# A change to a kernel

A Trainium2 kernel in Tile for eight cores. Each change is traced through the code before it is run; then its result is given, and at the end why.

## The inputs

From the reference program:

~~~python
kernel_name = 'mk_prb_d1_jaxref_r8_ab3586'
~~~

The reference program's inputs, by name, type and shape, before any split over the cores:

~~~text
L0_attn_input_seq_embs: bfloat16 [1, 2048, 256]
L0_attn_Wq: bfloat16 [256, 256]
L0_attn_Wk: bfloat16 [256, 256]
L0_attn_Wv: bfloat16 [256, 256]
L0_ffn_w_ln1: bfloat16 [256]
L0_ffn_wq: bfloat16 [256, 256]
L0_ffn_bq: bfloat16 [256]
L0_ffn_wk: bfloat16 [256, 256]
L0_ffn_bk: bfloat16 [256]
L0_ffn_wv: bfloat16 [256, 256]
L0_ffn_bv: bfloat16 [256]
L0_ffn_wo: bfloat16 [256, 256]
L0_ffn_w_ln2: bfloat16 [256]
L0_ffn_w_router: bfloat16 [256, 8]
L0_ffn_w_gate_e: bfloat16 [8, 256, 176]
L0_ffn_w_up_e: bfloat16 [8, 256, 176]
L0_ffn_w_down_e: bfloat16 [8, 176, 256]
L0_ffn_w_sh_gate: bfloat16 [256, 704]
L0_ffn_w_sh_up: bfloat16 [256, 704]
L0_ffn_w_sh_down: bfloat16 [704, 256]
L0_ffn_w_sh_eg: bfloat16 [256, 1]
~~~

## The kernel

This version passes the check below.

~~~python
import contextlib
import numpy as np
import ml_dtypes
import concourse.bass as bass
from concourse.kernels.custom_comms.mesh import tile_mesh_allgather_device
from concourse import mybir
F32 = mybir.dt.float32
BF = mybir.dt.bfloat16
FH = mybir.dt.float16
I32 = mybir.dt.int32
A = mybir.AluOpType
ACT = mybir.ActivationFunctionType
AX = mybir.AxisListType
ET = mybir.EngineType
RG = [list(range(8))]
EB = 82.0
L_LO, L_HI = 1.5e-34, 1e37
def input_shard_spec():
    return {}
def _consts():
    inv = 1.0 / 1000000.0 ** (np.arange(0, 16, 2, dtype=np.float64) / 16)
    ang = np.arange(2048, dtype=np.float64)[:, None] * inv[None, :]
    ang = np.concatenate([ang, ang], 1)
    cos, sin = np.cos(ang), np.sin(ang)
    sgn = np.where(np.arange(16) < 8, -1.0, 1.0)[None, :]
    rt = np.concatenate([cos * 0.25, sin * sgn * 0.25, cos, sin * sgn], 1)
    mA = np.zeros((16, 16))
    for dp in range(16):
        for h in range(16):
            if h < 15 - dp:
                mA[dp, h] = -30000.0
    sel9 = np.zeros((9, 17 * 128))
    for c in range(2112):
        sel9[min(c // 176, 8), c] = 1
    ks = np.zeros((128, 132))
    ks[0, [0, 64]] = 1.0
    ks[1, [32, 96]] = 1.0
    ks[:, 128] = 1.002 / 2
    ks[:, 129] = 1.0
    ks[[0, 32, 64, 96], 129] = 0.0
    ks[0:2, 0:128] *= 1.006 / 4
    return dict(
        ks=np.concatenate([np.eye(128), ks], 1).astype(np.float32),
        rt=rt.astype(np.float16),
        ident=np.eye(128).astype(np.float16),
        identb=np.eye(128).astype(ml_dtypes.bfloat16),
        mA=np.tile(mA.reshape(1, 256), (128, 1)).astype(np.float16),
        sel9=sel9.astype(np.float16),
    )
def kernel(tc, ins, outs):
    nc = tc.nc
    out = outs[0]
    I = {k.replace("L0_ffn_", "").replace("L0_attn_", "a_"): v[tuple([slice(None)] * len(v.shape))] for k, v in ins.items()}
    x = I["a_input_seq_embs"]
    C = {k: nc.inline_tensor(v, name="cst_" + k) for k, v in _consts().items()}
    V, S, G, T, SP = nc.vector, nc.scalar, nc.gpsimd, nc.tensor, nc.sync
    with contextlib.ExitStack() as st:
        st.enter_context(tc.block(schedule_with_timeline_sim=True))
        sb = st.enter_context(tc.sbuf_pool(name="sb", bufs=1))
        wk = st.enter_context(tc.sbuf_pool(name="wk", bufs=2))
        pp = st.enter_context(tc.sbuf_pool(name="pp", bufs=6))
        ps_s = st.enter_context(tc.psum_pool(name="ps_s", bufs=3))
        ps_a = st.enter_context(tc.psum_pool(name="ps_a", bufs=1))
        ps_m = st.enter_context(tc.psum_pool(name="ps_m", bufs=1))
        def t_(shape, dt, name, pool=sb, **k):
            return pool.tile(shape, dt, name=name, **k)
        def psm(dt=F32, n=512):
            return ps_m.tile([128, n], dt, name="m", tag="m")
        def pss(dt=F32, n=512):
            return ps_s.tile([128, 2, n], dt, name="s", tag="s")
        avb = ps_a.tile([128, 512], F32, name="avb")
        av = avb[:, 0:256]
        pid = SP.partition_id()
        xo = t_([128, 2, 256], BF, "xo")
        rt = t_([128, 2, 64], FH, "rt")
        xv = x[0].rearrange("(t n) c -> n t c", t=2)
        SP.dma_start(out=xo[:], in_=xv[bass.ds(pid * 128, 128)])
        rv = C["rt"][:, :].rearrange("(t n) c -> n t c", t=2)
        SP.dma_start(out=rt[:], in_=rv[bass.ds(pid * 128, 128)])
        wst = t_([128, 2, 768], BF, "wst")
        bia = t_([128, 512], BF, "bia")
        def ldw(i, n):
            S.dma_start(out=wst[:, :, 256 * i:256 * i + 256], in_=I[n].rearrange("(t p) c -> p t c", p=128))
        idt = t_([128, 128], FH, "idt")
        S.dma_start(out=idt[:], in_=C["ident"][:, :])
        identh = idt[:]
        wln1 = t_([128, 2], BF, "wln1")
        S.dma_start(out=wln1[:], in_=I["w_ln1"].rearrange("(t p) -> p t", p=128))
        ldw(0, "wq")
        ldw(1, "wk")
        ldw(2, "wv")
        mskA = t_([128, 256], FH, "mskA")
        maskA = mskA[:]
        kst = t_([128, 260], F32, "kst")
        identf, ksel, ksel1 = kst[:, 0:128], kst[0:2, 128:256], kst[:, 257:258]
        S.dma_start(out=kst[:], in_=C["ks"][:, :])
        for i, n in enumerate(["bq", "bk"]):
            SP.dma_start(out=bia[:, 256 * i:256 * i + 256], in_=I[n].unsqueeze(0).to_broadcast([128, 256]))
        identb = t_([128, 128], BF, "identb")
        SP.dma_start(out=identb[:], in_=C["identb"][:, :])
        wA = t_([128, 3, 2, 256], BF, "wA")
        for i, n in enumerate(["a_Wq", "a_Wk", "a_Wv"]):
            SP.dma_start(out=wA[:, i, :, :], in_=I[n].rearrange("(t p) c -> p t c", p=128))
        SP.dma_start(out=mskA[:], in_=C["mA"][:, :])
        wo = t_([128, 2, 256], BF, "wo")
        SP.dma_start(out=wo[:], in_=I["wo"].rearrange("(s p) c -> p s c", p=128))
        wln2 = t_([128, 2], BF, "wln2")
        SP.dma_start(out=wln2[:], in_=I["w_ln2"].rearrange("(t p) -> p t", p=128))
        wr = t_([128, 2, 9], BF, "wr")
        SP.dma_start(out=wr[:, :, 0:8], in_=I["w_router"].rearrange("(t p) e -> p t e", p=128))
        SP.dma_start(out=wr[:, :, 8:9], in_=I["w_sh_eg"].rearrange("(t p) e -> p t e", p=128))
        wrh = t_([128, 2, 9], BF, "wrh")
        G.tensor_scalar(wrh[:], wr[:], 0.5, None, A.mult)
        bvT = t_([128, 2], BF, "bvT")
        SP.dma_start(out=bvT[:], in_=I["bv"].rearrange("(t p) -> p t", p=128))
        sel9 = t_([9, 17 * 128], FH, "sel9")
        SP.dma_start(out=sel9[:], in_=C["sel9"][:, :])
        qa = [t_([128, 1024], FH, f"qa{t}") for t in range(2)]
        ka = [t_([128, 1024], FH, f"ka{t}") for t in range(2)]
        qf = [t_([128, 1024], FH, f"qf{t}") for t in range(2)]
        vext = [t_([128, 8, 64], BF, f"vext{t}") for t in range(2)]
        vsend = [t_([128, 8, 2, 32], BF, f"vsend{t}") for t in range(2)]
        qkp = [t_([128, 8, 2, 2, 32], FH, f"qkp{t}") for t in range(2)]
        eb = t_([128, 1], F32, "eb")
        for t in range(2):
            V.memset(qkp[t][:], 0.0)
            V.memset(qkp[t][:, :, 1, :, 0:1], -1.0)
            G.memset(vsend[t][:, :, :, 16:32], 0.0)
            G.memset(vsend[t][:, :, :, 16:17], 1.0)
        kbm = [t_([2, 16], F32, f"kbm{t}") for t in range(2)]
        kmat = [t_([128, 8], F32, f"kmat{t}") for t in range(2)]
        kpad = t_([128, 2, 272], FH, "kpad")
        vpad = t_([128, 2, 272], FH, "vpad")
        G.memset(kpad[:], 0.0)
        G.memset(vpad[:], 0.0)
        def rsqrt(y, v, shape, pool):
            V.tensor_scalar(y.bitcast(I32), v.bitcast(I32), -0.5, 1597463007.0, A.mult, A.add)
            a = pool.tile(shape, F32, name="rsa", tag="rsa")
            for _ in range(2):
                V.tensor_tensor(out=a[:], in0=v, in1=y, op=A.mult)
                V.scalar_tensor_tensor(out=a[:], in0=a[:], scalar=-0.5, in1=y, op0=A.mult, op1=A.mult)
                V.scalar_tensor_tensor(out=y, in0=a[:], scalar=1.5, in1=y, op0=A.add, op1=A.mult)
        pwr = t_([128, 1], F32, "pwr")
        G.memset(pwr[:], -0.5)
        s6 = t_([128, 2, 6], F32, "s6")
        mv = t_([128, 2, 2], F32, "mv")
        xc = t_([128, 2, 256], FH, "xc")
        vs = t_([128, 2, 2], F32, "vs")
        sd = t_([128, 2, 2], F32, "sd")
        rr = t_([128, 2, 2], F32, "rr")
        for t in range(2):
            V.bn_stats(s6[:, t, :], xo[:, t, :])
            V.bn_aggr(mv[:, t, :], s6[:, t, :])
            V.tensor_scalar(xc[:, t, :], xo[:, t, :], mv[:, t, 0:1], None, A.subtract)
            V.tensor_scalar(vs[:, t, 0:1], mv[:, t, 1:2], 1.0 + 1e-6, 1e-11, A.mult, A.add)
            V.tensor_scalar(vs[:, t, 1:2], mv[:, t, 1:2], 1e-5, None, A.add)
            S.activation(sd[:, t, :], vs[:, t, :], ACT.Sqrt)
            V.reciprocal(rr[:, t, :], sd[:, t, :])
        w1f = t_([128, 2], F32, "w1f")
        V.tensor_copy(w1f[:], wln1[:])
        w2f = t_([128, 2], F32, "w2f")
        G.tensor_copy(w2f[:], wln2[:])
        hT = t_([128, 2, 2, 128], FH, "hT")
        def project(t):
            pt = pss(FH, 1024)
            for kt in range(2):
                T.transpose(pt[:, kt, 0:128], xc[:, t, 128 * kt:128 * kt + 128], identh)
            for kt in range(2):
                V.tensor_scalar(hT[:, t, kt, :], pt[:, kt, 0:128], w1f[:, kt:kt + 1], None, A.mult)
            pj = pss()
            for x_ in (1, 0):
                for kt in range(2):
                    T.matmul(pj[:, x_, 0:256], lhsT=hT[:, t, kt, :], rhs=wst[:, kt, 256 * x_:256 * x_ + 256],
                             start=kt == 0, stop=kt == 1)
            pv = psm()
            for kt in range(2):
                T.matmul(pv[:, 0:256], lhsT=hT[:, t, kt, :], rhs=wst[:, kt, 512:768], start=kt == 0, stop=kt == 1)
            qk = wk.tile([128, 2, 16, 16], FH, name="qk")
            rtv = rt[:, t, :].rearrange("p (x s e) -> p x s e", x=2, s=2)
            t1 = wk.tile([128, 2, 16, 16], FH, name="t1")
            t2 = wk.tile([128, 2, 16, 16], FH, name="t2")
            sqs = wk.tile([128, 2, 16, 16], F32, name="sqs")
            n2 = wk.tile([128, 2, 16], F32, name="n2")
            for x_ in (1, 0):
                V.scalar_tensor_tensor(out=qk[:, x_].rearrange("p h d -> p (h d)"), in0=pj[:, x_, 0:256], scalar=rr[:, t, 0:1],
                                       in1=bia[:, 256 * x_:256 * x_ + 256], op0=A.mult, op1=A.add)
                S.activation(sqs[:, x_].rearrange("p h d -> p (h d)"), qk[:, x_].rearrange("p h d -> p (h d)"), ACT.Square)
                for hf in range(2):
                    (V, G)[x_].tensor_tensor(out=t2[:, x_, :, 8 * hf:8 * hf + 8], in0=qk[:, x_, :, 8 - 8 * hf:16 - 8 * hf],
                                             in1=rtv[:, x_, 1, 8 * hf:8 * hf + 8].unsqueeze(1).to_broadcast([128, 16, 8]),
                                             op=A.mult)
            V.tensor_tensor(out=t1[:], in0=qk[:], in1=rtv[:, :, 0, :].unsqueeze(2).to_broadcast([128, 2, 16, 16]), op=A.mult)
            kn = wk.tile([128, 16], F32, name="kn")
            qn = qkp[t][:, :, 0, :, 0]
            if t == 0:
                V.tensor_reduce(n2[:, 1, :], sqs[:, 1], axis=AX.X, op=A.add)
                S.activation(kn[:], n2[:, 1, :], ACT.Sqrt)
                V.tensor_reduce(n2[:, 0, :], sqs[:, 0], axis=AX.X, op=A.add)
                S.activation(qn, n2[:, 0, :].rearrange("p (s e) -> p s e", e=2), ACT.Sqrt)
            else:
                for x_ in (1, 0):
                    V.tensor_reduce(n2[:, x_, :], sqs[:, x_], axis=AX.X, op=A.add)
                ny = wk.tile([128, 2, 16], F32, name="ny")
                G.tensor_scalar(ny[:].bitcast(I32), n2[:].bitcast(I32), 0.5, 532487669.0, A.mult, A.add)
                nr = wk.tile([128, 2, 16], F32, name="nr")
                V.reciprocal(nr[:], ny[:])
                G.tensor_tensor(out=nr[:], in0=n2[:], in1=nr[:], op=A.mult)
                G.tensor_tensor(out=ny[:], in0=ny[:], in1=nr[:], op=A.add)
                G.tensor_scalar(kn[:], ny[:, 1, :], 0.5, None, A.mult)
                G.tensor_scalar(qn, ny[:, 0, :].rearrange("p (s e) -> p s e", e=2), 0.5, None, A.mult)
            S.activation(vsend[t][:, :, :, 0:16], pv[:, 0:256].rearrange("p (s h d) -> p s h d", s=8, h=2), ACT.Copy,
                         scale=rr[:, t, 0:1])
            if t == 0:
                warm = t_([128, 1], F32, "warm")
                S.activation(warm[:], n2[:, 0, 0:1], ACT.Exp, scale=0.0)
                V.tensor_scalar(eb[:], warm[:], EB, None, A.mult)
            for x_ in range(2):
                V.tensor_tensor(out=qkp[t][:, :, x_, :, 1:17],
                                in0=t1[:, x_].rearrange("p (s e) d -> p s e d", e=2),
                                in1=t2[:, x_].rearrange("p (s e) d -> p s e d", e=2), op=A.add)
            yield
            kT = pss()[:, 0, :]
            T.transpose(kT[0:16, 0:128], kn[:], identf)
            kmx = wk.tile([16, 1], F32, name="kmx")
            V.tensor_reduce(kmx[:], kT[0:16, 0:128], axis=AX.X, op=A.max)
            pq = psm(FH, 1024)
            for i in range(8):
                T.transpose(pq[:, 128 * i:128 * i + 128], qkp[t][:, i].rearrange("p x e d -> p (x e d)"), identh)
            qkT = t_([128, 8, 128], FH, f"qkT{t}")
            S.activation(qkT[:, 0:4, :].rearrange("p i n -> p (i n)"), pq[:, 0:512], ACT.Copy)
            V.tensor_copy(qkT[:, 4:8, :].rearrange("p i n -> p (i n)"), pq[:, 512:1024])
            with tc.collective(replica_groups=RG, shared_outs=[kbm[t][:, 0:8], qa[t][0:64, :], ka[t][0:64, :], vext[t][:]],
                               sems=3) as cc:
                s0, s1, s2 = cc.sems
                n0 = cc.remote_dma_broadcast_einops(kbm[t][:, 0:8].rearrange("e (r n) -> e r n", n=1), kmx[:], remote_sem=s0,
                                                    rearrange="R (S e) n -> S e R n")
                n = 0
                for x_ in range(2):
                    n += cc.remote_dma_broadcast_einops((qa, ka)[x_][t][0:64, :].rearrange("p (r n) -> p r n", r=8),
                                                        qkT[64 * x_:64 * x_ + 64], remote_sem=s1, rearrange="R p S n -> S p R n")
                n2_ = cc.remote_dma_broadcast_einops(vext[t][:], vsend[t][:].rearrange("p s h f -> p s (h f)"),
                                                     remote_sem=s2, rearrange="R p S f -> S p R f")
                cc.wait_inc(s0, n0, acquire=[kbm[t][:, 0:8]])
                cc.wait_inc(s1, n, acquire=[qa[t][0:64, :], ka[t][0:64, :]])
                cc.wait_inc(s2, n2_, acquire=[vext[t][:]])
            yield
        def shifts(t):
            V.tensor_tensor_scan(kbm[t][:, 8:16], kbm[t][:, 0:8], kbm[t][:, 0:8], kbm[0][:, 15:16] if t else 0.0, A.max, A.max)
            pk = pss()[:, 0, :]
            T.matmul(pk[:, 0:8], lhsT=ksel, rhs=kbm[t][:, 8:16], start=True, stop=True)
            S.activation(kmat[t][:], pk[:, 0:8], ACT.Identity, bias=ksel1)
        wg = t_([128, 2, 2112], BF, "wg")
        wu = t_([128, 2, 2112], BF, "wu")
        wd = t_([128, 17, 256], BF, "wd")
        def load_experts(part):
            def gate(*regions):
                if part:
                    for r_ in regions:
                        G.tensor_copy(r_, vext[part - 1][0:r_.shape[0], 0, 0:1])
            def routed(w, n, kt):
                gate(w[:, kt, 0:1])
                SP.dma_start(out=w[:, kt, 0:1408].rearrange("p (e i) -> p e i", e=8),
                             in_=I[n][:, 128 * kt:128 * kt + 128, :].rearrange("e p i -> p e i"))
            def shared(w, n):
                gate(w[:, 0, 1408:1409])
                SP.dma_start(out=w[:, :, 1408:2112], in_=I[n].rearrange("(t p) i -> p t i", p=128))
            if part == 0:
                routed(wg, "w_gate_e", 0)
                shared(wg, "w_sh_gate")
            elif part == 1:
                routed(wg, "w_gate_e", 1)
                shared(wu, "w_sh_up")
            else:
                routed(wu, "w_up_e", 0)
                routed(wu, "w_up_e", 1)
                gate(wd[:, 0, 0:1], wd[:, 11, 0:1], wd[0:64, 16, 0:1])
                SP.dma_start(out=wd[:, 0:11, :], in_=I["w_down_e"].rearrange("e i h -> (e i) h").rearrange("(t p) h -> p t h", p=128))
                SP.dma_start(out=wd[:, 11:16, :], in_=I["w_sh_down"][0:640, :].rearrange("(t p) h -> p t h", p=128))
                SP.dma_start(out=wd[0:64, 16, :], in_=I["w_sh_down"][640:704, :])
        load_experts(0)
        def prep(c):
            t, lc = c // 2, 512 * (c % 2)
            for b in range(4 * (c % 2), 4 * (c % 2) + 4):
                o, i_, k_ = qf[t][0:64, 128 * b:128 * b + 128], qa[t][0:64, 128 * b:128 * b + 128], kmat[t][0:64, b:b + 1]
                if c == 0 and b < 2:
                    S.activation(o, i_, ACT.Copy, scale=k_)
                else:
                    V.tensor_scalar(o, i_, k_, None, A.mult)
            if c:
                SP.dma_start(out=qf[t][64:128, lc:lc + 512], in_=qf[t][0:64, lc:lc + 512])
            if c % 2 == 0:
                SP.dma_start(out=ka[t][64:128, :], in_=ka[t][0:64, :])
        pcap = t_([128, 128], BF, "pcap")
        G.memset(pcap[:], 3.0e38)
        G.affine_select(out=pcap[:], in_=pcap[:], pattern=[[1, 128]], compare_op=A.is_ge, fill=0.0, base=0,
                        channel_multiplier=-1)
        csend = [t_([128, 8, 2, 32], F32, f"csend{t}") for t in range(2)]
        crecv = [t_([128, 16, 32], F32, f"crecv{t}") for t in range(2)]
        ptiles = {}
        last_p = [None]
        def scores(c, kb, s=None, mask=False):
            t, lc = c // 2, 512 * (c % 2)
            w0 = max(0, kb - 4 * c) * 128
            s = pss() if s is None else s
            for h in range(2):
                g = 32 * (h + 2 * (kb % 2 if 4 * c + kb >= 8 else 0))
                m = mask and kb >= 4 * c
                for a, b in ((w0 + 128, 512), (w0, w0 + 128)) if m else ((w0, 512),):
                    if a < b:
                        T.matmul(s[:, h, a:b], lhsT=ka[kb // 8][g:g + 32, 128 * (kb % 8):128 * (kb % 8) + 128],
                                 rhs=qf[t][g:g + 32, lc + a:lc + b], start=True, stop=not (m and a == w0),
                                 tile_position=(g, 0))
                if m:
                    T.matmul(s[:, h, w0:w0 + 128], lhsT=cmask[:], rhs=identh, start=False, stop=True)
            return s
        def expo(c, kb, s, p=None):
            w0 = max(0, kb - 4 * c) * 128
            p = pp.tile([128, 2, 512], BF, name="p") if p is None else p
            S.activation(p[:, :, w0:512], s[:, :, w0:512], ACT.Exp, bias=eb[:])
            if kb >= 4 * c:
                V.tensor_tensor(out=p[:, :, w0:w0 + 128], in0=p[:, :, w0:w0 + 128],
                                in1=pcap[:].unsqueeze(1).to_broadcast([128, 2, 128]), op=A.min)
            ptiles[c, kb] = p
            last_p[0] = p
        def avm(c, kb):
            b0 = max(0, kb - 4 * c)
            p = ptiles.pop((c, kb))
            for h in range(2):
                for j in range(4):
                    T.matmul(av[32 * j:32 * j + 32, 128 * h + 32 * b0:128 * h + 128].rearrange("p (b i) -> p b i", i=32),
                             lhsT=vext[kb // 8][:, kb % 8, 32 * h:32 * h + 32],
                             rhs=p[:, h, :].rearrange("k (b j i) -> k j b i", j=4, i=32)[:, j, b0:, :],
                             start=kb == 0 and h == 0, stop=kb == 4 * c + 3 and h == 1, tile_position=(0, 32 * j))
            if kb == 4 * c + 3:
                for h in range(2):
                    V.transpose(csend[c // 2][:, 4 * (c % 2):4 * (c % 2) + 4, h, :],
                                av[:, 128 * h:128 * h + 128].rearrange("p (b e) -> p b e", e=32))
        def exchange(t):
            with tc.collective(replica_groups=RG, shared_outs=[crecv[t][:]], sems=1) as cc:
                (rs,) = cc.sems
                n = cc.remote_dma_broadcast_einops(crecv[t][:].rearrange("p (r h) f -> p r (h f)", h=2),
                                                   csend[t][:].rearrange("p s h f -> p s (h f)"),
                                                   remote_sem=rs, rearrange="R p S f -> S p R f")
                cc.wait_inc(rs, n, acquire=[crecv[t][:]])
        cmask = t_([128, 128], FH, "cmask")
        G.memset(cmask[:], 0.0)
        G.affine_select(out=cmask[:], in_=cmask[:], pattern=[[-1, 128]], compare_op=A.is_ge, fill=-60000.0, base=0,
                        channel_multiplier=1)
        onef = t_([128, 1], F32, "onef")
        G.memset(onef[:], 1.0)
        def guard():
            ge = t_([128, 2, 16], F32, "ge")
            for t in range(2):
                lv = csend[t][:].rearrange("p s h f -> p (s h) f")[:, :, 16]
                G.tensor_scalar(ge[:, t, :], lv, L_LO, None, A.is_ge)
                V.scalar_tensor_tensor(out=ge[:, t, :], in0=lv, scalar=L_HI, in1=ge[:, t, :], op0=A.is_le, op1=A.mult)
            okc = t_([128, 1], F32, "okc")
            V.tensor_reduce(okc[:], ge[:].rearrange("p t s -> p (t s)"), axis=AX.X, op=A.min)
            pc = psm()
            T.matmul(pc[0:1, 0:1], lhsT=okc[:], rhs=onef[:], start=True, stop=True)
            mine = t_([1, 1], F32, "mine")
            V.tensor_copy(mine[:], pc[0:1, 0:1])
            every = t_([1, 8], F32, "every")
            tile_mesh_allgather_device(tc, every[:].rearrange("p (r n) -> p r n", n=1), mine[:], "R p n -> S p R n",
                                       replica_groups=RG)
            low = t_([1, 1], F32, "low")
            V.tensor_reduce(low[:], every[:], axis=AX.X, op=A.min)
            flag = t_([1, 1], I32, "flag")
            V.tensor_scalar(flag[:], low[:], 127.5, None, A.is_lt)
            return flag
        def true_max():
            qz = [t_([64, 1024], FH, f"qz{t}") for t in range(2)]
            mt = t_([128, 16, 4, 32], FH, "mt")
            V.memset(mt[:], 0.0)
            V.memset(eb[:], 0.0)
            dup = t_([64, 128], FH, "dup")
            for i in range(2):
                V.tensor_copy(dup[:, 64 * i:64 * i + 64], idt[0:64, 0:64])
            for t in range(2):
                V.tensor_scalar(qz[t][:], qa[t][0:64, :], ksel1[0:64], None, A.mult)
            for b in range(16):
                t, q0 = b // 8, 128 * (b % 8)
                mm = wk.tile([128, 2, 4], F32, name="mm")
                for h in range(2):
                    for seg in range(b // 4 + 1):
                        nb = min(4, b + 1 - 4 * seg)
                        s = pss()
                        diag = 4 * seg + nb - 1 == b
                        T.matmul(s[:, 0, 0:128 * nb], lhsT=qz[t][32 * h:32 * h + 32, q0:q0 + 128],
                                 rhs=ka[seg // 2][32 * h:32 * h + 32, 512 * (seg % 2):512 * (seg % 2) + 128 * nb],
                                 start=True, stop=not diag, tile_position=(32 * h, 0))
                        if diag:
                            T.matmul(s[:, 0, 128 * nb - 128:128 * nb], lhsT=identh, rhs=cmask[:], start=False, stop=True)
                        V.tensor_reduce(mm[:, h, seg:seg + 1], s[:, 0, 0:128 * nb], axis=AX.X, op=A.max)
                    for g in (h, h + 2):
                        V.tensor_reduce(mt[:, b, g, 0:1], mm[:, h, 0:b // 4 + 1], axis=AX.X, op=A.max)
                s = pss()
                T.matmul(s[:, 0, 0:128], lhsT=dup[:], rhs=qz[t][:, q0:q0 + 128], start=True, stop=False)
                T.matmul(s[:, 0, 0:128], lhsT=mt[:, b, :, :].rearrange("p g e -> p (g e)"), rhs=identh, start=False, stop=True)
                V.tensor_copy(qf[t][:, q0:q0 + 128], s[:, 0, 0:128])
        def redo():
            true_max()
            for c, kb in units:
                expo(c, kb, scores(c, kb, mask=True))
                avm(c, kb)
            for t in range(2):
                exchange(t)
                for _ in tail(t, t == 1):
                    pass
        xn = t_([128, 2, 256], F32, "xn")
        xnb = t_([128, 2, 256], FH, "xnb")
        xnT = t_([128, 2, 2, 128], FH, "xnT")
        waT = t_([128, 2, 3, 256], BF, "waT")
        base = t_([128, 2, 256], F32, "base")
        bx = t_([128, 2, 256], F32, "bx")
        xnv = t_([128, 2, 256], F32, "xnv")
        bvr = t_([128, 2, 128], BF, "bvr")
        G.tensor_copy(bvr[:], bvT[:].unsqueeze(2).to_broadcast([128, 2, 128]))
        qA = [t_([128, 256], FH, f"qA{t}") for t in range(2)]
        def prepA():
            for t in range(2):
                V.tensor_scalar(xn[:, t, :], xo[:, t, :], mv[:, t, 0:1], rr[:, t, 1:2], A.subtract, A.mult)
                G.tensor_copy(xnb[:, t, :], xn[:, t, :])
            yield
            pw = pss(BF, 1024)
            for i in range(3):
                pwv = pw[:, i // 2, 512 * (i % 2):512 * (i % 2) + 512].rearrange("p (k o) -> p k o", k=2)
                for it in range(2):
                    for ot in range(2):
                        T.transpose(pwv[:, it, 128 * ot:128 * ot + 128], wA[:, i, ot, 128 * it:128 * it + 128], identb)
                S.activation(waT[:, :, i, :].rearrange("p k (d h) -> p k h d", d=16),
                             pwv.rearrange("p k (h d) -> p k h d", h=16), ACT.Copy)
            px = psm(FH, 1024)
            pxv = px[:, 0:512].rearrange("p (t k n) -> p t k n", t=2, k=2)
            for t in range(2):
                for kt in range(2):
                    T.transpose(pxv[:, t, kt, :], xnb[:, t, 128 * kt:128 * kt + 128], identh)
            V.tensor_copy(xnT[:], pxv)
            yield
            pa = pss()
            for i in range(3):
                o = pa[:, i // 2, 256 * (i % 2):256 * (i % 2) + 256]
                for it in range(2):
                    T.matmul(o, lhsT=xnT[:, 0, it, :], rhs=waT[:, it, i, :], start=it == 0, stop=it == 1)
                S.activation((qA[0][:], kpad[:, 0, 16:272], vpad[:, 0, 16:272])[i], o, ACT.Copy)
            yield
        def prepB():
            pb = psm()
            for kt in range(2):
                T.matmul(pb[:, 0:256], lhsT=bvr[:, kt, :], rhs=wo[:, kt, :], start=kt == 0, stop=kt == 1)
            V.tensor_tensor(out=xnv[:], in0=pb[:, 0:256].unsqueeze(1).to_broadcast([128, 2, 256]), in1=xn[:], op=A.add)
            yield
            for i in range(3):
                if i != 1:
                    pa = psm()
                o = pa[:, 256 * (i % 2):256 * (i % 2) + 256]
                for it in range(2):
                    T.matmul(o, lhsT=xnT[:, 1, it, :], rhs=waT[:, it, i, :], start=it == 0, stop=it == 1)
                V.tensor_copy((qA[1][:], kpad[:, 1, 16:272], vpad[:, 1, 16:272])[i], o)
                yield
        def win(tl, t, outer, inner, d0, nd):
            b = tl[:, t, :]
            return bass.AP(b.tensor, b.offset + 1 + d0 * outer, [b.ap[0], (outer, nd), (inner, 16), (1, 16)])
        def branchA(t, eng1, eng2):
            prod = t_([128, 16, 16, 16], FH, "prod", wk)
            hp = t_([128, 8, 16, 16], FH, "hp", wk)
            def products(mk, eng):
                for d0 in range(0, 16, 2):
                    eng.tensor_tensor(out=prod[:, d0:d0 + 2], in0=mk(d0)[0], in1=mk(d0)[1], op=A.mult)
                    if d0 >= 8 and d0 % 4 == 2:
                        V.tensor_tensor(out=hp[:, d0 - 10:d0 - 6], in0=prod[:, d0 - 10:d0 - 6], in1=prod[:, d0 - 2:d0 + 2], op=A.add)
                    if d0 % 4 == 2:
                        yield
            qv = qA[t][:].rearrange("p (d h) -> p d h", d=16)
            yield from products(lambda d0: (qv[:, d0:d0 + 2].unsqueeze(2).to_broadcast([128, 2, 16, 16]),
                                            win(kpad, t, 16, 1, d0, 2)), eng1)
            hf = hp[:].rearrange("p d a b -> p d (a b)")
            V.tensor_tensor(out=hf[:, 0:4], in0=hf[:, 0:4], in1=hf[:, 4:8], op=A.add)
            V.tensor_tensor(out=hf[:, 0:2], in0=hf[:, 0:2], in1=hf[:, 2:4], op=A.add)
            yield
            sA = wk.tile([128, 256], F32, name="sA")
            V.tensor_tensor(out=sA[:], in0=hf[:, 0], in1=hf[:, 1], op=A.add)
            V.tensor_tensor(out=sA[:], in0=sA[:], in1=maskA, op=A.add)
            mA = wk.tile([128, 16], F32, name="mA")
            pSv = sA[:].rearrange("p (e h) -> p e h", e=16)
            V.tensor_reduce(mA[:], pSv.rearrange("p e h -> p h e"), axis=AX.X, op=A.max)
            dA = wk.tile([128, 16, 16], F32, name="dA")
            V.tensor_tensor(out=dA[:], in0=pSv, in1=mA[:].unsqueeze(1).to_broadcast([128, 16, 16]), op=A.subtract)
            pA = wk.tile([128, 16, 16], FH, name="pA")
            if t:
                yield
            S.activation(pA[:], dA[:], ACT.Exp)
            yield
            lA = wk.tile([128, 16], F32, name="lA")
            V.tensor_reduce(lA[:], pA[:].rearrange("p e h -> p h e"), axis=AX.X, op=A.add)
            rA = wk.tile([128, 16], F32, name="rA")
            V.reciprocal(rA[:], lA[:])
            prod = t_([128, 16, 16, 16], FH, "prod", wk, tag="prod")
            hp = t_([128, 8, 16, 16], FH, "hp", wk, tag="hp")
            yield from products(lambda d0: (pA[:, d0:d0 + 2].unsqueeze(2).to_broadcast([128, 2, 16, 16]),
                                            win(vpad, t, 1, 16, d0, 2)), eng2)
            hf = hp[:].rearrange("p d a b -> p d (a b)")
            V.tensor_tensor(out=hf[:, 0:4], in0=hf[:, 0:4], in1=hf[:, 4:8], op=A.add)
            V.tensor_tensor(out=hf[:, 0:2], in0=hf[:, 0:2], in1=hf[:, 2:4], op=A.add)
            yield
            sO = wk.tile([128, 256], F32, name="sO")
            V.tensor_tensor(out=sO[:], in0=hf[:, 0], in1=hf[:, 1], op=A.add)
            oA = wk.tile([128, 256], F32, name="oA")
            V.tensor_tensor(out=oA[:].rearrange("p (h d) -> p h d", h=16), in0=sO[:].rearrange("p (d h) -> p h d", d=16),
                            in1=rA[:].unsqueeze(2).to_broadcast([128, 16, 16]), op=A.mult)
            G.tensor_tensor(out=bx[:, t, :], in0=oA[:], in1=xo[:, t, :], op=A.add)
            yield
        oall = [t_([128, 8, 256], BF, f"oall{t}") for t in range(2)]
        def tail(t, last):
            def psc(dt=F32, n=256):
                if not last:
                    return psm(dt, 512 if dt == F32 else 1024)[:, 0:n]
                return avb[:, 0:n] if dt == F32 else avb[:, 0:n // 2].bitcast(dt)
            rl = wk.tile([128, 16], F32, name="rl")
            V.reciprocal(rl[:], crecv[t][:, :, 16])
            cn = wk.tile([128, 256], FH, name="cn")
            V.tensor_tensor(out=cn[:].rearrange("p (h d) -> p h d", h=16), in0=crecv[t][:, :, 0:16],
                            in1=rl[:].unsqueeze(2).to_broadcast([128, 16, 16]), op=A.mult)
            yield
            pt = psc(FH)
            for kt in range(2):
                T.transpose(pt[:, 128 * kt:128 * kt + 128], cn[:, 128 * kt:128 * kt + 128], identh)
            cT = wk.tile([128, 2, 128], FH, name="cT")
            V.tensor_copy(cT[:].rearrange("p k n -> p (k n)"), pt[:, 0:256])
            yield
            po = psc()
            for kt in range(2):
                T.matmul(po[:, 0:256], lhsT=cT[:, kt, :], rhs=wo[:, kt, :], start=kt == 0, stop=kt == 1)
            x2 = wk.tile([128, 256], F32, name="x2")
            V.tensor_tensor(out=x2[:], in0=po[:, 0:256], in1=xnv[:, t, :], op=A.add)
            yield
            sq = wk.tile([128, 256], F32, name="sq")
            ss = wk.tile([128, 1], F32, name="ss")
            S.activation(sq[:], x2[:], ACT.Square, accum_out=ss[:])
            V.tensor_scalar(ss[:], ss[:], 1.0 / 256, 1e-6, A.mult, A.add)
            r2 = wk.tile([128, 1], F32, name="r2")
            if last:
                G.tensor_tensor(out=r2[:], in0=ss[:], in1=pwr[:], op=A.pow)
            else:
                rsqrt(r2[:], ss[:], [128, 1], wk)
            h2 = wk.tile([128, 256], FH, name="h2")
            V.tensor_scalar(h2[:], x2[:], r2[:], None, A.mult)
            yield
            ph = psc(FH)
            for kt in range(2):
                T.transpose(ph[:, 128 * kt:128 * kt + 128], h2[:, 128 * kt:128 * kt + 128], identh)
            h2T = wk.tile([128, 2, 128], FH, name="h2T")
            for kt in range(2):
                if last and kt:
                    S.activation(h2T[:, kt, :], ph[:, 128 * kt:128 * kt + 128], ACT.Copy, scale=w2f[:, kt:kt + 1])
                else:
                    V.tensor_scalar(h2T[:, kt, :], ph[:, 128 * kt:128 * kt + 128], w2f[:, kt:kt + 1], None, A.mult)
            yield
            pl = psc()
            for kt in range(2):
                T.matmul(pl[:, 0:9], lhsT=h2T[:, kt, :], rhs=wrh[:, kt, :], start=kt == 0, stop=kt == 1)
            yield
            t8 = wk.tile([128, 8], F32, name="t8")
            V.max(t8[:], pl[:, 0:8])
            ee = wk.tile([128, 8], F32, name="ee")
            es = wk.tile([128, 1], F32, name="es")
            th = wk.tile([128, 1], F32, name="th")
            top = wk.tile([128, 8], F32, name="top")
            cmh = wk.tile([128, 9], FH, name="cmh")
            if last:
                S.activation(ee[:], pl[:, 0:8], ACT.Tanh, bias=t8[:, 0:1], scale=-1.0)
                S.activation(th[:], pl[:, 8:9], ACT.Tanh)
                V.tensor_scalar(top[:], pl[:, 0:8], t8[:, 1:2], None, A.is_ge)
                V.tensor_scalar(ee[:], ee[:], 1.0, None, A.add)
                V.tensor_scalar(th[:], th[:], 0.5, 0.5, A.mult, A.add)
                V.reciprocal(ee[:], ee[:])
                V.tensor_reduce(es[:], ee[:], axis=AX.X, op=A.add)
                V.scalar_tensor_tensor(out=cmh[:, 0:8], in0=ee[:], scalar=-0.5, in1=top[:], op0=A.add, op1=A.mult)
                V.tensor_scalar(es[:], es[:], -4.0, None, A.add)
            else:
                nl1 = wk.tile([128, 1], F32, name="nl1")
                V.tensor_scalar(nl1[:], t8[:, 0:1], -2.0, None, A.mult)
                S.activation(th[:], pl[:, 8:9], ACT.Tanh)
                S.activation(ee[:], pl[:, 0:8], ACT.Exp, bias=nl1[:], scale=2.0, accum_out=es[:])
                V.tensor_scalar(top[:], pl[:, 0:8], t8[:, 1:2], None, A.is_ge)
                V.tensor_tensor(out=cmh[:, 0:8], in0=ee[:], in1=top[:], op=A.mult)
                V.tensor_scalar(th[:], th[:], 0.5, 0.5, A.mult, A.add)
            V.tensor_tensor(out=cmh[:, 8:9], in0=th[:], in1=es[:], op=A.mult)
            V.reciprocal(es[:], es[:])
            yield
            pc = psc(FH)
            T.transpose(pc[0:9, 0:128], cmh[:], identh)
            combT = wk.tile([9, 128], FH, name="combT")
            V.tensor_copy(combT[:], pc[0:9, 0:128])
            yield
            cbs = wk.tile([128, 17, 128], BF, name="cbs")
            act = wk.tile([128, 17, 128], BF, name="act")
            def cbs_group(i0, pb):
                n = min(4, 17 - i0)
                m = 128 if i0 < 16 else 64
                for i in range(n):
                    T.matmul(pb[0:m, 128 * i:128 * i + 128], lhsT=sel9[:, 128 * (i0 + i):128 * (i0 + i) + m], rhs=combT[:],
                             start=True, stop=True)
                o = cbs[0:m, i0:i0 + n, :].rearrange("p i n -> p (i n)")
                if last and i0 in (4, 12):
                    return pb[0:m, 0:128 * n]
                S.activation(o, pb[0:m, 0:128 * n], ACT.Copy)
                return o
            def gu_group(i0):
                n = min(4, 17 - i0)
                m = 128 if i0 < 16 else 64
                gu = pss()
                pg, pu = gu[:, 0, :], gu[:, 1, :]
                for p_, w in ((pg, wg), (pu, wu)):
                    for i in range(n):
                        for kt in range(2):
                            T.matmul(p_[0:m, 128 * i:128 * i + 128], lhsT=w[:, kt, 128 * (i0 + i):128 * (i0 + i) + m],
                                     rhs=h2T[:, kt, :], start=kt == 0, stop=kt == 1)
                nn = 128 * n
                tv = pp.tile([128, 512], BF, name="tv")
                tu = wk.tile([128, 512], BF, name="tu")
                S.activation(tu[0:m, 0:nn], pg[0:m, 0:nn], ACT.Silu)
                V.tensor_tensor(out=tv[0:m, 0:nn], in0=tu[0:m, 0:nn], in1=pu[0:m, 0:nn], op=A.mult)
                return tv, nn, m, n
            def act_group(i0, o, tv, nn, m, n):
                V.tensor_tensor(out=act[0:m, i0:i0 + n, :].rearrange("p i n -> p (i n)"), in0=tv[0:m, 0:nn], in1=o, op=A.mult)
            def down(i0):
                for it in range(i0, min(i0 + 4, 17)):
                    m = 128 if it < 16 else 64
                    T.matmul(py, lhsT=act[0:m, it, :], rhs=wd[0:m, it, :], start=it == 0, stop=it == 16)
            gs = range(0, 17, 4)
            if last:
                rs = []
                for i0 in gs:
                    rs.append(gu_group(i0))
                    yield
                py = avb[:, 256:512]
                sl = [pss() for _ in range(3)]
                os = [cbs_group(i0, sl[g // 2][:, g % 2, :]) for g, i0 in enumerate(gs)]
                for i0, o, r_ in zip(gs, os, rs):
                    act_group(i0, o, *r_)
                    if i0:
                        down(i0 - 4)
            else:
                os = []
                for i0 in gs:
                    os.append(cbs_group(i0, psm()))
                py = psm()[:, 0:256]
                for i0, o in zip(gs, os):
                    act_group(i0, o, *gu_group(i0))
                    if i0:
                        down(i0 - 4)
                    yield
            down(16)
            G.tensor_tensor(out=base[:, t, :], in0=bx[:, t, :], in1=x2[:], op=A.add)
            og = wk.tile([128, 256], BF, name="og")
            V.scalar_tensor_tensor(out=og[:], in0=py, scalar=es[:], in1=base[:, t, :], op0=A.mult, op1=A.add)
            yield
            tile_mesh_allgather_device(tc, oall[t][:], og[:], "R p f -> S p R f", replica_groups=RG, stream="out")
            SP.dma_start(out=out[0, 1024 * t:1024 * t + 1024, :].rearrange("(r p) f -> p r f", p=128), in_=oall[t][:])
            yield
        dm0 = t_([128, 1], F32, "dm0")
        G.memset(dm0[:], 0.0)
        units = [(c, kb) for c in range(4) for kb in range(4 * c + 4)]
        import itertools
        pA_ = prepA()
        fill1 = itertools.chain(branchA(0, G, G), branchA(1, V, V))
        pB_ = prepB()
        fill2 = tail(0, False)
        def pump(g, n):
            for _ in range(n):
                if next(g, 0) == 0:
                    break
        p0, p1 = project(0), project(1)
        next(p0)
        next(p0)
        next(pA_)
        next(p1)
        next(pA_)
        shifts(0)
        prep(0)
        next(pA_)
        prev = []
        for u in range(0, len(units), 2):
            pair = units[u:u + 2]
            c, kb = pair[0]
            ss = [scores(*k) for k in pair]
            for k, s in zip(pair, ss):
                expo(*k, s)
            for k in prev:
                avm(*k)
                if k == (1, 7):
                    exchange(0)
            prev = pair
            if (c, kb) == (0, 0):
                load_experts(1)
                prep(1)
                next(p1)
            if (c, kb) == (0, 2):
                shifts(1)
                prep(2)
                prep(3)
                load_experts(2)
            if c < 2:
                pump(pB_, 1)
            pump(fill1, 2 if c < 2 else 1)
            if c == 2 and kb >= 2:
                pump(fill2, 2 if kb >= 6 else 1)
        for k in prev:
            avm(*k)
        exchange(1)
        pump(fill1, 100)
        dm = t_([128, 1], F32, "dm")
        S.activation(dm[:], last_p[0][:, 0, 384:385], ACT.Silu)
        fill3 = tail(1, True)
        for i in range(8):
            pump(fill3, 1)
            pump(fill2, 1)
        pump(fill2, 100)
        flag = guard()
        pump(fill3, 100)
        fv = nc.values_load(flag[0:1, 0:1], engines=(ET.PE, ET.DVE, ET.Activation, ET.Pool, ET.SP), min_val=0, max_val=1)
        with tc.If(fv != 0):
            redo()
~~~

## The check

Each version is built for the chip and then run in the instruction-level simulator with its race detector on. The run must end, and the outputs must be finite and agree with the reference within bounds. A version can fail by a data race, a semaphore race, a deadlock, NaN or inf, wrong values, a read of memory that it has not written, or a refusal by the build. The simulator fills memory that was never written with NaN and refuses most reads of bytes that still belong to an earlier tile. Tile gives a tile its slot at its first write; tiles of one tag take their slots in the order in which the code first writes them, while other ready work may be reordered; a deadlock over slots is found when the kernel is built.

## Change 1, to the kernel above

~~~diff
--- before.py
+++ after.py
@@ -684,6 +684,8 @@
         for u in range(0, len(units), 2):
             pair = units[u:u + 2]
             c, kb = pair[0]
+            if (c, kb) == (3, 4):
+                wt = psm()
             ss = [scores(*k) for k in pair]
             for k, s in zip(pair, ss):
                 expo(*k, s)
@@ -704,6 +706,9 @@
             if c < 2:
                 pump(pB_, 1)
             pump(fill1, 2 if c < 2 else 1)
+            if c == 3 and 4 <= kb <= 10:
+                for _ in range(2):
+                    T.matmul(wt[:], lhsT=identh, rhs=qf[0][:, 0:512], start=True, stop=True)
             if c == 2 and kb >= 2:
                 pump(fill2, 2 if kb >= 6 else 1)
         for k in prev:
~~~

### Trace

1. The diff in order.
   - Hunk 1: at the pair starting `(3, 4)`, `wt = psm()` asks for a [128, 512] F32 tile, tag "m", pool `ps_m`, bufs=1, one 2 KiB bank.
   - Hunk 2: after `pump(fill1, ...)`, for c == 3 and kb in 4..10, two matmuls write `wt[:]` from `lhsT=identh` and `rhs=qf[0][:, 0:512]`, each with start and stop. No semaphore is named, and nothing reads `wt`.

2. Trip count. `units` holds 4 + 8 + 12 + 16 = 40 entries, stepped in twos, and each c starts on an even index. For c = 3 the kb of a pair's head is 0, 2, 4, ..., 14. The condition holds at 4, 6, 8 and 10, so 8 matmuls run. `wt` is bound at kb 4, before its first use in that same trip.

3. Can the single slot of tag "m" be held by another tile when `wt` is first written? The users of `psm` are `project`, `prepB`, `prepA`, `tail(0, False)` and `guard`. `pump(pB_, 1)` runs only for c < 2, over 6 trips. `prepB` has 4 yields, so it is exhausted by then. `branchA` takes no PSUM. The remaining candidate is `fill2`.

4. Pumps of `fill2` in c = 2: kb 2 and 4 give one each, kb 6, 8 and 10 give two each, so 8 in all. The yields of `tail` fall after cn (1), cT (2), x2 (3), h2 (4), h2T (5), the `pl` matmuls (6), the reciprocal of es (7) and combT (8). A stop at 6 would leave `pl` live. The stop is at 8, where `V.tensor_copy(combT[:], pc[0:9, 0:128])` has already been traced, so `pc` can be released. `wt` gets the slot with no cycle.

5. The next "m" tile after `wt` is in `cbs_group(i0, psm())`, at the ninth pump of `fill2`, after the unit loop. All eight writers of `wt` precede it in the code, and no access to `wt` follows. The missing reader leaves only the matmuls for the release to depend on. No deadlock arises here.

6. Legality of the matmul: 128 contraction rows on both operands, both fp16, 128 stationary columns, 512 moving columns, fp32 output of 512 × 4 = 2048 bytes. The Trainium skill's PSUM page limits one output to one bank, and this fills exactly one. Each matmul starts its own group, so repeated writes to the bank do not accumulate.

7. Who writes the bytes of `qf[0][:, 0:512]`, all 128 partitions? The tile is `t_([128, 1024], FH, f"qf{t}")`, and no memset touches it. The writers lie in `prep`:
   - `prep(0)`: t = 0, lc = 0, b = 0..3 writes `qf[t][0:64, 128 * b:128 * b + 128]`, which is rows 0-63, columns 0-511.
   - `prep(1)`: t = 0, lc = 512, rows 0-63, columns 512-1023.
   - The upper copy is `if c: SP.dma_start(out=qf[t][64:128, lc:lc + 512], ...)`. With c = 0 it is skipped. With c = 1 it fills rows 64-127, columns 512-1023.
   - `prep(2)` and `prep(3)` have t = 1 and touch `qf[1]`.

8. Is there another writer of rows 64-127, columns 0-511? `true_max` copies into `qf[t][:, q0:q0 + 128]` over all rows, but only inside `redo()`, under the `tc.If` traced after the loop. No other line writes it before c = 3.

9. Did the unchanged code read that quarter? In `scores`, `g = 32 * (h + 2 * (kb % 2 if 4 * c + kb >= 8 else 0))`. For c = 0, kb is at most 3, so g is 0 or 32 and only rows 0-63 of columns 0-511 are read. For c = 1, upper rows are read at columns from 640. The quarter was deliberately left unfilled, and the new `rhs` is its first reader.

10. Consequence: the first added matmul streams 64 × 512 fp16 elements that were never written. `identh` does not mask them, since all 128 rows contract, and NaN × 0 would also spread down each column. `wt` reaches no output, so the fault lies in the read itself.

11. Weighing: slot order, bank size and operand shapes close. The read of unwritten rows 64-127 occurs on every schedule and every core, at the first added matmul. NaN landing in `wt` is only its consequence. The forecast is a failure by a read of memory never written.

Verdict before the run: it reads memory that it has not written, or goes out of bounds (chance of passing: 4 in 100).

### Result

The version read memory that it had not written, or went out of bounds.

~~~text
concourse.bass_interp.WorkerFailure: Worker process crashed during simulation: 1 (exit code 1), 2 (exit code 1), 3 (exit code 1), 4 (exit code 1), 5 (exit code 1), 6 (exit code 1), 7 (exit code 1), 8 (exit code 1)
Worker 1 raised RuntimeError: Attempt to read data for sbuf tensor qf0_158 (id: 26) accessed memory that's partially uninitialized
(The other workers' errors are in this exception's `raised`, and on stderr.)
~~~

## Trying a fix

Steps 7 to 10 found this fault. The message's `qf0_158` (id 26) is `qf[0]`; "partially uninitialized" fits rows 64-127 of columns 0-511 in the added `rhs`. All eight workers crashed; the printed error is worker 1's. The repair needs 512 columns written on all 128 rows.

~~~diff
--- before.py
+++ after.py
@@ -709,5 +709,5 @@
             if c == 3 and 4 <= kb <= 10:
                 for _ in range(2):
-                    T.matmul(wt[:], lhsT=identh, rhs=qf[0][:, 0:512], start=True, stop=True)
+                    T.matmul(wt[:], lhsT=identh, rhs=qf[0][:, 512:1024], start=True, stop=True)
             if c == 2 and kb >= 2:
                 pump(fill2, 2 if kb >= 6 else 1)
~~~

`prep(1)` writes rows 0-63 of columns 512-1023 and its DMA fills rows 64-127, so the new `rhs` is wholly written before c = 3. The shape stays 128 by 512, the output still fills one bank, and no space is added. Only `redo()` rewrites `qf[0]` later, which Tile orders. The remaining risk is a hidden fault in the single "m" slot, which eight fill2 pumps appear to leave releasable. Chance of passing: 93 in 100.

The patched version passed the check.

The pass confirms that columns 512-1023 of `qf[0]` are written on all 128 rows before the first added read, and that no second fault hid behind the first in the check; the patched version was not run on a chip. The patch cures the read. It keeps all 8 matmuls, their shape and the bank they fill. The c = 1 `scores` already read rows 0-63 of those columns, and rows 64-127 of columns 640-1023.

## Why change 1 failed

The deciding rule is that a plain matmul may not read bytes that were never written; it comes from the check. A full-height operand of a plain matmul needs every row written, whether or not its result is used. Before the change `scores` kept off the unwritten rows: for c = 0, `4 * c + kb` is below 8, so g is 0 or 32.

On a chip (not run) the stale values would reach only `wt`, which nothing reads and whose bank later groups restart with `start=True`, so the printed code shows harm only to the checker.

The trace in hindsight. Steps 7 to 9 decided it, and they hold: the writers of `qf[0]`, the skipped copy at c = 0, and the rows that `scores` reads. Recounted: 40 units, four trips at kb 4, 6, 8 and 10 with 8 matmuls, and 8 pumps of `fill2` during c = 2.

The counts of step 3 hold too: in `prepB` one yield follows `xnv` and one ends each of the three loop trips, which is 4, and c < 2 gives 6 trips (2 + 4).

A deadlock over slots is found when the kernel is built, and the failing version got as far as simulation, so its slot order held; the patched version keeps `wt = psm()` at the same place and passes, which supports step 5.

To carry over. When an added instruction reads rows or columns of a tile that no earlier code read, list the writers of every row and column it covers, including copies skipped by a condition such as `if c:`.
